# A change to a kernel

A Trainium2 kernel in raw Bass. Each change is traced through the code before it is run; then its result is given, and at the end why.

## The inputs

From the reference program:

~~~python
kernel_name = 'mk_gps_d2_gnn_r8_9f1b54'
~~~

The reference program's inputs, by name, type and shape:

~~~text
x: float32 [6250, 256]
src: int32 [206250]
dst: int32 [206250]
edge_type_16: int32 [206250]
L0_gnn_W: float32 [256, 256]
L0_gnn_attn_l: float32 [1, 8, 32]
L0_gnn_attn_r: float32 [1, 8, 32]
L0_gnn_bias: float32 [256]
L0_mix_Wqkv: float32 [256, 768]
L0_mix_Wproj: float32 [256, 256]
L0_mix_bproj: float32 [256]
L0_mix_ln_g: float32 [256]
L0_mix_ln_b: float32 [256]
L0_mix_Wg1: float32 [256, 64]
L0_mix_bg1: float32 [64]
L0_mix_Wg2: float32 [64, 256]
L0_mix_bg2: float32 [256]
L0_ffn_gamma: float32 [256]
L0_ffn_beta: float32 [256]
L0_ffn_Wr: float32 [256, 8]
L0_ffn_br: float32 [8]
L0_ffn_W1: float32 [8, 256, 512]
L0_ffn_b1: float32 [8, 512]
L0_ffn_W2: float32 [8, 512, 256]
L0_ffn_b2: float32 [8, 256]
L1_gnn_basis: float32 [8, 256, 256]
L1_gnn_comp: float32 [16, 8]
L1_gnn_root: float32 [256, 256]
L1_gnn_bias: float32 [256]
L1_mix_Wq: float32 [256, 256]
L1_mix_Wkv: float32 [512, 256]
L1_mix_Wproj: float32 [256, 256]
L1_mix_bproj: float32 [256]
L1_ffn_router_w: float32 [8, 256]
L1_ffn_w1: float32 [8, 256, 256]
L1_ffn_b1: float32 [8, 256]
L1_ffn_w2: float32 [8, 256, 256]
L1_ffn_b2: float32 [8, 256]
~~~

## The kernel

This version passes the check below. Parts that the changes do not touch are left out, as marked.

~~~python
from contextlib import ExitStack, contextmanager
import concourse.bass as bass
from concourse import mybir
P = 128
G = 8
R = 7
LAG = 4
GE = G * P
C = 256
KC = C // P
HEADS = 8
D = C // HEADS
REL = 16
NE = 8
U = 4
AHEAD = 3
BASE = 6
HW = D + 1
HC1 = HEADS * HW
HROW = HC1 + HEADS
# ... lines 21 to 32 left out
ds = bass.ds
# ... lines 34 to 74 left out
def normalise_stats(nc, name, src, mean, rstd, eps, NB, twice=False, width=C, rstd_twice=None, six=None):
# ... lines 76 to 79 left out
    with ExitStack() as c:
# ... lines 81 to 84 left out
        spread = c.enter_context(nc.sbuf_tensor(name + "_spread", [P, n, NB], F32))
        root = c.enter_context(nc.sbuf_tensor(name + "_root", [P, n, NB], F32))
        var_ready = c.enter_context(nc.semaphore(name + "_var_ready"))
        root_ready = c.enter_context(nc.semaphore(name + "_root_ready"))
# ... lines 89 to 117 left out
def opening(nc, z, S, k, mean, rstd, rstd2, ratio, wqc):
# ... lines 119 to 125 left out
    with ExitStack() as c:
        sem = c.enter_context(semaphores(nc, "op_"))
        sb = lambda n, s, d=F32: c.enter_context(nc.sbuf_tensor("op_" + n, s, d))
# ... lines 129 to 163 left out
        row = sb("row", [P, 2, HROW])
# ... lines 165 to 168 left out
        of_bounds, of_weights, of_late, made, cvt, tab, tab2, tab3, ended = (sem(x) for x in (
            "of_bounds", "of_weights", "of_late", "made", "cvt", "tab", "tab2", "tab3", "ended"))
        held, used, begun = (sem(x) for x in ("held", "used", "begun"))
        x_in = [sem(f"x_in{q}") for q in range(len(spans))]
        ready, folding, folded, var_ready, root_ready, scaled = (sem(x) for x in (
            "ready", "folding", "folded", "var_ready", "root_ready", "scaled"))
        staged, turned, back, both, kept, rowed = (sem(x) for x in (
            "staged", "turned", "back", "both", "kept", "rowed"))
        stored = [sem("stored0"), sem("stored1")]
        turns_out = [sem(f"turns_out{u}") for u in range(4)]
        ints, others = hold[:, 0:z.COLS], hold[:, z.COLS:2 * z.COLS]
        turns = hold[:, 0:2 * z.ROWS * GE].rearrange("p (q n) -> p q n", q=2)
        with nc.Block() as block:
# ... lines 182 to 233 left out
            def _(p):
# ... lines 235 to 238 left out
                p.memset(k.ones[:], 1.0)
                p.iota(limit[:], [[0, 1]], base=0, channel_multiplier=P,
# ... lines 241 to 245 left out
                p.iota(iotas[:], [[1, P]], base=0, channel_multiplier=0)
                p.iota(k.pair_group[:], [[1, nch * P]], base=0, channel_multiplier=0)
                p.iota(gid[:], [[P, nch]], base=0, channel_multiplier=1,
                       allow_small_or_imprecise_dtypes=True)
                p.iota(blockno[:], [[1, NB - 1]], base=1, channel_multiplier=0,
                       allow_small_or_imprecise_dtypes=True)
                p.iota(place_i[:], [[0, 1]], base=0, channel_multiplier=1)
                p.iota(k.place[:], [[0, 1]], base=0, channel_multiplier=1,
                       allow_small_or_imprecise_dtypes=True).then_inc(made, 1)
                p.wait_ge(ready, 1)
# ... lines 256 to 263 left out
            def _(act):
# ... lines 265 to 276 left out
                for b in range(NB):
# ... lines 278 to 280 left out
                    act.activation(kn[:, b * C:(b + 1) * C], psK[:, b % 2, 0:C], ACT.Identity, scale=ratio[:, b:b + 1]
# ... lines 282 to 319 left out
            def _(v):
                v.memset(st[:], 1.0).then_inc(ready, 1)
# ... lines 322 to 332 left out
                def stats(q):
# ... lines 334 to 345 left out
                    for n, (more, least) in enumerate(scales):
                        v.tensor_scalar(spread[:, n, lo:hi], tmp[:, 2, lo:hi], more / C, least, ALU.mult, ALU.add)
                    v.drain()
                    for n, (more, least) in enumerate(scales):
# ... lines 350 to 369 left out
                v.tensor_copy(k.iota[:], iotas[:])
# ... lines 371 to 377 left out
                for b in range(NB):
# ... lines 379 to 384 left out
                    v.tensor_scalar(row[:, u, HC1:HROW], psH[:, u, C:C + HEADS], share, None, ALU.mult)
                    v.tensor_scalar(row[:, u, 0:HC1].rearrange("p (h w) -> p h w", w=HW)[:, :, 0:D],
# ... lines 387 to 412 left out
                    if b == rows_at:
                        v.wait_ge(held, 16)
                        v.tensor_tensor(hold[:], hold[:], parts[:].to_broadcast([P, z.CHUNKS * GE]), ALU.bitwise_and)
# ... lines 416 to 418 left out
                        v.tensor_scalar(k.pair_node[:], blocks[:], float(P), None, ALU.mult)
                        v.tensor_tensor(k.pair_group[:], k.pair_group[:], k.pair_block[:], ALU.subtract)
                        v.drain()
                        v.tensor_scalar(k.pair_group[:], k.pair_group[:], z.NGT - 1, None, ALU.min)
# ... lines 423 to 435 left out
        lowed, low_turned, low_known, low_spread, topped, top_turned, known, normed, normed_too, less, powered, summed = (
            sem(x) for x in ("lowed", "low_turned", "low_known", "low_spread", "topped", "top_turned", "known",
                             "normed", "normed_too", "less", "powered", "summed"))
        psC = psH
        types = hold[:, 0:z.COLS]
        with nc.Block() as block:
            @block.gpsimd
            def _(p):
                for b in range(NB):
                    if b % 3 == 2:
                        continue
                    if b >= 4:
                        p.wait_ge(summed, b - 3)
# ... lines 449 to 473 left out
            def _(pe):
# ... lines 475 to 484 left out
                pe.matmul(psT[:, 0, 0:2], k.ones[0:1, :], lowest[:], start=True, stop=True).then_inc(low_spread, 1)
                for b in range(NB):
# ... lines 487 to 495 left out
                    t.then_inc(summed, 1)
            @block.vector
            def _(v):
# ... lines 499 to 502 left out
                for kc in range(KC):
                    o = v.tensor_scalar(kcol[:, kc, :], k.ones[:], top[:, kc:kc + 1], None, ALU.mult)
# ... lines 505 to 513 left out
                for b in range(NB):
                    if b >= 4:
                        v.wait_ge(summed, b - 3)
# ... lines 517 to 521 left out
                    if b == 1:
                        v.wait_ge(low_spread, 1)
                        v.tensor_copy(k.least[:, 0:1], psT[:, 0, 0:1])
                        v.tensor_scalar(k.least[:, 1:2], psT[:, 0, 1:2], -1.0, None, ALU.mult)
                    if b == 4:
                        v.tensor_scalar(starts[:], starts[:], -BIG, None, ALU.mult).then_inc(begun, 1)
                    if b == 8:
                        v.wait_ge(held, 80)
                        v.tensor_copy(k.dstf[:], ints)
# ... lines 531 to 535 left out
        step, worked = sem("step"), sem("worked")
# ... lines 537 to 576 left out
def mix_out(nc, z, k, S, wqc, ratio):
# ... lines 578 to 581 left out
    with ExitStack() as c:
        sem = c.enter_context(semaphores(nc, "mo_"))
        sb = lambda n, s, d=F32: c.enter_context(nc.sbuf_tensor("mo_" + n, s, d))
# ... lines 585 to 593 left out
        bias = sb("bias", [P, 2, C])
# ... lines 595 to 602 left out
        of_first, of_weights, prepared, halved, joined, turned_bias, curve_ready, hidden, gelu, gated, sig, timed, projected, added, biased = (
            sem(x) for x in ("of_first", "of_weights", "prepared", "halved", "joined", "turned_bias", "curve_ready", "hidden", "gelu", "gated", "sig",
                             "timed", "projected", "added", "biased"))
        x_in = [sem(f"x_in{i}") for i in range(NQ)]
        saved = [sem(f"saved{u}") for u in range(4)]
# ... lines 608 to 610 left out
        loads = [(g2[:], S["L0_mix_Wg2"]),
                 (wp[:], rows_of(S["L0_mix_Wproj"])), (bias[:, 0, :], S["L0_mix_bproj"].partition_broadcast(P)),
                 (bias[:, 1, :], S["L0_gnn_bias"].partition_broadcast(P))]
# ... lines 614 to 619 left out
        with nc.Block() as block:
# ... lines 621 to 642 left out
            def _(p):
                p.wait_ge(joined, 1)
                for b in range(NB + 8):
                    if b % 8 == 2 and b // 8 < R:
                        fetch(p, k, k.h_dram, k.src_at, k.ring, k.gathered, b // 8)
                    if b < NB:
                        p.tensor_tensor(rows(b), rows(b), bias[:, 0, :], ALU.add).then_inc(biased, 1)
# ... lines 650 to 653 left out
            def _(act):
                def curve(i):
                    act.wait_ge(hidden, i + 1)
                    act.activation(hid[:, i % 2, 0:size(i)], psG[:, i % 2, 0:size(i)], ACT.Gelu, bias=bg[:, 0:1]
# ... lines 658 to 660 left out
                for i in range(NQ):
                    if i + 1 < NQ:
                        curve(i + 1)
                    for m in range(KC):
# ... lines 665 to 667 left out
                        act.activation(gate[:, m, 0:size(i)], psV[:, m, 0:size(i)], ACT.Tanh, bias=half[:, m:m + 1],
                                       scale=0.5).then_inc(sig, 1)
# ... lines 670 to 723 left out
            def _(v):
# ... lines 725 to 740 left out
                v.tensor_tensor(bias[:, 0, :], bias[:, 0, :], bias[:, 1, :], ALU.add).then_inc(joined, 1)
# ... lines 742 to 753 left out
def report_groups(nc, z, block, k, gathered, ready, room, freed, start, flags=None, flagged=None):
    @block.sync
    def _(sp):
# ... lines 757 to 766 left out
        for g in range(z.NGT):
# ... lines 768 to 771 left out
            sp.sem_inc(ready, 1)
            past = g - LAG
            if past >= 0:
                pair = sp.value_load(k.last_pair[0:1, past:past + 1], min_val=1, max_val=z.T)
                sp.wait_ge(freed, pair + start)
                sp.sem_inc(room, 1)
                if flags is not None and past % G == G - 1 and past // G + 2 < batches:
                    flags_of(past // G + 2)
def fetch(p, k, table, rows, ring, gathered, g):
    for j in range(G):
        p.indirect_dma_start(ring[:, (g % R) * G + j, :], None, table,
                             bass.IndirectOffsetOnAxis(ap=rows[:, g * G + j:g * G + j + 1], axis=0)
                             ).then_inc(gathered[g % R], 16)
def gather_groups(nc, z, block, k, table, rows, ring, gathered, room, go, begun=0):
    @block.gpsimd
    def _(p):
        for g in range(begun, z.NG):
            if g >= R:
                p.wait_ge(room, g - R + 1)
            p.sem_inc(go, 1)
            fetch(p, k, table, rows, ring, gathered, g)
class Ahead:
    def __init__(self, eng, c, name, table, lo, n, most):
        self.eng, self.table, self.lo, self.n, self.most = eng, table, lo, n, most
        self.regs = [c.enter_context(eng.register(f"{name}{q}")) for q in range(n)]
    def load(self, t):
        self.eng.load(self.regs, self.table[0:1, ds(t + self.lo, self.n)])
        self.values = [self.eng.snap(r, min_val=0, max_val=self.most) for r in self.regs]
    def at(self, d):
        return self.values[d - self.lo]
def one_of(eng, table, t, most):
    return eng.value_load(table[0:1, ds(t, 1)], min_val=0, max_val=most)
def done(t):
    return t + BASE + 1
def start_at(eng, value, *sems):
    for s in sems:
        eng.sem_inc(s, value)
def attention(nc, z, k, S, early):
    NB = z.NB
    with ExitStack() as c:
        sem = c.enter_context(semaphores(nc, "ga_"))
        sb = lambda n, s, d=F32: c.enter_context(nc.sbuf_tensor("ga_" + n, s, d))
        attend(nc, z, k, S)
        early.close()
        rows = k.xb[:].rearrange("p (b f) -> p b f", f=XW)
        heads = rows[:, :, 0:HC1].rearrange("p b (h w) -> p b h w", w=HW)
# ... lines 818 to 822 left out
        with nc.Block() as block:
            restored = [sem(f"restored{q}") for q in range(len(parts))]
# ... lines 825 to 830 left out
            def _(v):
# ... lines 832 to 834 left out
                for q, (lo, hi) in enumerate(parts):
                    n = hi - lo
                    v.drain()
                    v.tensor_tensor(mean[:, 0:n, :].rearrange("p b (h d) -> p b h d", d=D), heads[:, lo:hi, :, 0:D],
                                    rden[:, lo:hi, :].unsqueeze(3).to_broadcast([P, n, HEADS, D]), ALU.mult)
                    v.drain()
                    v.wait_ge(restored[q], 16)
                    v.tensor_tensor(rows[:, lo:hi, 0:C], mean[:, 0:n, :], xs[:, lo:hi, :], ALU.add)
def numbers(nc, k, sem, psN):
    with nc.Block() as block:
        @block.tensor
        def _(pe):
            pe.matmul(psN[:, 0:P], k.ones[0:1, :], k.iota[0:1, :], start=True, stop=True)
def spread_nodes(pe, k, psB, g, half):
    return pe.matmul(psB[:, half * 512:(half + 1) * 512], k.pick[:, ds(g % 64, 1)].to_broadcast([P, P]),
                     k.node_rows[:, ds(g // 64 * GE + half * 512, 512)], start=True, stop=True)
def attend(nc, z, k, S):
    A2 = 2 * HEADS
# ... lines 853 to 858 stand in the diff
        ring = k.ring
        flags = sb("flags", [GH, 2 * G * P], BF16)
        hot = sb("hot", [P, U, G, P])
        hot_t = sb("hot_t", [P, 2, GE], BF16)
        sta = sb("sta", [P, G, HEADS])
        scan = sb("scan", [GH, P])
        apart = sb("apart", [P, GE], BF16)
        here = sb("here", [P, z.NCH * P])
        ends = sb("ends", [P, G, HEADS])
        peaks = sb("peaks", [P, 2, G, HEADS], BF16)
        red = sb("red", [P, HEADS])
        both = sb("both", [P, 2, 2, G + 1, HEADS])
        own = sb("own", [P, HEADS])
        theirs = sb("theirs", [P, G, HEADS])
        split = sb("split", [P, z.NB * HEADS * PARTS], BF16)
        bent = sb("bent", [P, 2, G + 1, HEADS])
        arg = sb("arg", [P, 2, G + 1, HEADS])
        msg = sb("msg", [P, 2, G, MROW])
        psN = c.enter_context(nc.psum_tensor("ga_psN", [P, 512], F32))
        psW = c.enter_context(nc.psum_tensor("ga_psW", [P, 512], F32))
        psB = c.enter_context(nc.psum_tensor("ga_psB", [P, GE], F32))
# ... lines 880 to 885 stand in the diff
            "ready", "room", "go", "pe_go", "staged", "turned", "scanned", "spread", "spent", "marked"))
        shifts, args, weights, messages, summed, faded = (
            sem(x) for x in ("shifts", "args", "weights", "messages", "summed", "faded"))
        fading = sb("fading", [P, 2, HEADS])
        psQ_v = psI[:, 2 * P:2 * P + GH].rearrange("p (j h) -> p j h", j=G)
# ... lines 891 to 897 stand in the diff
                rows = k.a12[:].rearrange("p (b a) -> p b a", a=A2)
                left = msg[:].rearrange("p u j f -> p (u j f)")[:, 0:z.NB * HEADS].rearrange("p (b h) -> p b h", h=HEADS)
                parts = split[:].rearrange("p (b h a) -> p b h a", h=HEADS, a=PARTS)
                v.tensor_scalar(rows[:, :, 0:HEADS], rows[:, :, HEADS:], 0.0, k.least[:, 0:1], ALU.mult, ALU.add)
                v.tensor_copy(parts[:, :, :, 2], rows[:, :, HEADS:])
                v.drain()
                v.tensor_copy(parts[:, :, :, 0], rows[:, :, 0:HEADS])
                v.tensor_tensor(left, rows[:, :, HEADS:], parts[:, :, :, 2], ALU.subtract)
                v.drain()
                v.tensor_tensor(parts[:, :, :, 1], rows[:, :, 0:HEADS], parts[:, :, :, 0], ALU.subtract)
                v.tensor_copy(parts[:, :, :, 3], left)
                v.drain()
                v.tensor_tensor(parts[:, :, :, 4], left, parts[:, :, :, 3], ALU.subtract)
                v.tensor_scalar(here[:], k.pair_node[:], k.place[:, 0:1], -1.0, ALU.add, ALU.mult)
        numbers(nc, k, sem, psN)
        with nc.Block() as block:
            report_groups(nc, z, block, k, gathered, ready, room, messages, BASE - 1, flags, flagged)
            gather_groups(nc, z, block, k, k.h_dram, k.src_at, ring, gathered, room, go, R)
            def slot(g):
                return (g % R) * G
            @block.scalar
# ... lines 919 to 924 stand in the diff
                        cols = k.xb[:, ds(b * XW + h * HW, HW)]
                        o = act.activation(cols, cols, ACT.Identity, scale=fading[:, u % 2, h:h + 1])
                    o.then_inc(faded, 1)
                def step(t, u, group, block_no):
                    early = isinstance(t, int)
                    now = t + BASE if early else act.snap(t + BASE)
                    if not early or t >= 1:
                        act.wait_ge(messages, now)
                        act.nop()
                        fade(t - 1, u + 1, block_no)
                    if not early or t + 1 >= 0:
                        act.wait_ge(args, now)
                        act.nop()
                        act.activation(w[:, (u + 1) % 2, 0:G, :], arg[:, (u + 1) % 2, 0:G, :], ACT.Exp).then_inc(weights, 1)
# ... lines 939 to 951 stand in the diff
                        act.drain()
                        act.activation(hot_t[:, (u + 3) % 2, :], apart[:], ACT.Relu, bias=k.ones[:, 0:1], scale=-1.0
# ... lines 954 to 964 stand in the diff
                pe.sem_inc(turned, BASE - 5)
                pe.sem_inc(summed, BASE)
                pe.sem_inc(spread, BASE - 4)
                def sum_up(t, u, part):
                    for j in part:
                        o = pe.matmul(psS[:, u % 2, 0:MROW], hot[:, u, j, :], msg[:, u % 2, j, :],
                                      start=j == 0, stop=j == G - 1)
                    return o
                def step(t, u, group, block_no):
                    early = isinstance(t, int)
                    now = t + BASE if early else pe.snap(t + BASE)
                    n0, n2, n3, n4 = (not early or t + q >= 0 for q in (0, 2, 3, 4))
                    if n0:
                        pe.wait_ge(messages, now)
                        sum_up(t, u, range(0, G // 2))
                    if n3:
                        pe.wait_ge(spent, now)
                        spread_nodes(pe, k, psB, group(3), 0)
                        spread_nodes(pe, k, psB, group(3), 1).then_inc(spread, 1)
                    if n2:
                        pe.wait_ge(shifts, now)
                        for j in range(G):
                            pe.matmul(psL_v[:, j, :, :], hot_t[:, u % 2, j * P:(j + 1) * P],
# ... lines 988 to 993 stand in the diff
                                pe.matmul(psX_v[:, j, :], ones, peaks[:, q, j, :], start=q == 0, stop=q == 1)
                    if n4:
                        pe.wait_ge(scanned, now)
                        pe.sem_inc(pe_go, 1)
                        pe.transpose(psI[:, 2 * P:2 * P + GH], scan[:], k.ident[0:GH, 0:GH])
                    pe.wait_ge(staged, now)
                    pe.sem_inc(pe_go, 1)
                    pe.transpose(psI[0:GH, 0:P], sta[:].rearrange("p j h -> p (j h)"), k.ident[:]).then_inc(turned, 1)
                    if n0:
                        sum_up(t, u, range(G // 2, G)).then_inc(summed, 1)
                for t in range(-5, U):
                    step(t, t % U, lambda d: one_of(pe, k.pair_group, max(t + d, 0), z.NGT - 1),
                         lambda d: one_of(pe, k.pair_block, max(t + d, 0), z.NB - 1))
                with pe.Fori(1, z.T // U) as i, ExitStack() as held:
                    groups = Ahead(pe, held, "pe_g", k.pair_group, 3, U, z.NGT - 1)
# ... lines 1009 to 1014 left out
            def _(v):
                v.sem_inc(shifts, BASE - 3)
                v.sem_inc(marked, BASE - 4)
                v.sem_inc(scanned, BASE - 5)
                v.sem_inc(args, BASE - 2)
                v.sem_inc(messages, BASE - 1)
                def fade(t, u, b):
                    heads = k.xb[:, ds(b * XW, HC1)].rearrange("p (h w) -> p h w", w=HW)
                    v.tensor_tensor(heads, heads, fading[:, u % 2, :].unsqueeze(2).to_broadcast([P, HEADS, HW]),
# ... lines 1024 to 1027 left out
                def step(t, u, group, block_no):
                    early = isinstance(t, int)
                    now = t + BASE if early else v.snap(t + BASE)
                    n0, n1, n2, n3 = (not early or t + q >= 0 for q in (0, 1, 2, 3))
                    before = not early or t >= 1
# ... lines 1033 to 1039 left out
                    v.wait_ge(turned, now)
                    if n3:
                        lasts = k.last[:, ds(group(3) * G, G)].unsqueeze(2).to_broadcast([P, G, HEADS])
# ... lines 1043 to 1051 left out
                    if n1:
                        v.tensor_tensor(both[:, s1, 0, 0:G, :], ring[:, ds(slot(group(1)), G), HC1:HROW], theirs[:],
# ... lines 1054 to 1057 left out
                    if n2:
                        v.scalar_tensor_tensor(own[:], red[:], k.least[:, 0:1], tops[:, 0:HEADS], ALU.add, ALU.max)
                        v.tensor_tensor(both[:, s2, 0, G, :], tops[:, 0:HEADS], tops[:, HEADS:], ALU.add)
                    v.drain()
                    if n1:
                        v.scalar_tensor_tensor(bent[:], both[:, s1, :, :, :], SLOPE, both[:, s1, :, :, :], ALU.mult,
                                               ALU.max)
                    if n2:
                        v.tensor_copy(pieces[:, :, 0], own[:])
                    v.drain()
                    if n2:
                        v.tensor_tensor(pieces[:, :, 1], own[:], pieces[:, :, 0], ALU.subtract).then_inc(shifts, 1)
                    if n1:
                        v.tensor_tensor(arg[:, s1, :, :], bent[:, 0, :, :], bent[:, 1, :, :], ALU.subtract).then_inc(args, 1)
                    if n0:
# ... lines 1073 to 1080 stand in the diff
                    if before:
                        v.wait_ge(faded, now)
                        add_up(t - 1, u + 1, block_no(-1))
                    if n1:
                        g = group(1)
                        v.tensor_tensor(msg[:, s1, :, HC1:], psN[:, 0:REL].unsqueeze(1).to_broadcast([P, G, REL]),
                                        k.etf[:, ds(g * G, G)].unsqueeze(2).to_broadcast([P, G, REL]), ALU.is_equal)
                        v.wait_ge(weights, now)
                        v.scalar_tensor_tensor(
                            msg[:, s1, :, 0:HC1].rearrange("p j (h w) -> p j h w", w=HW),
                            w[:, s1, 0:G, :].unsqueeze(3).to_broadcast([P, G, HEADS, HW]), MOST,
                            ring[:, ds(slot(g), G), 0:HC1].rearrange("p j (h w) -> p j h w", w=HW),
                            ALU.min, ALU.mult).then_inc(messages, 1)
                for t in range(-4, U):
                    step(t, t % U, lambda d: one_of(v, k.pair_group, max(t + d, 0), z.NGT - 1),
                         lambda d: one_of(v, k.pair_block, max(t + d, 0), z.NB - 1))
                with v.Fori(1, z.T // U) as i, ExitStack() as held:
                    groups = Ahead(v, held, "dve_g", k.pair_group, 1, U + 3, z.NGT - 1)
# ... lines 1099 to 1105 left out
                fade(t, t, one_of(v, k.pair_block, t, z.NB - 1))
                v.drain()
                v.wait_ge(summed, t + 1 + BASE)
                add_up(t, t, one_of(v, k.pair_block, t, z.NB - 1))
class Later:
    pass
def relation_rows(nc, z, k, S, late):
# ... lines 1113 to 1115 left out
    with ExitStack() as c:
        sem = c.enter_context(semaphores(nc, "rr_"))
        sb = lambda n, s, d=F32: c.enter_context(nc.sbuf_tensor("rr_" + n, s, d))
# ... lines 1119 to 1124 left out
        bias = sb("bias", [P, 2, C])
# ... lines 1126 to 1141 left out
        of_keys, of_basis, of_late, ready, staged, turned, back, keyed, floored, powered, kept_keys, summed = (
            sem(x) for x in ("of_keys", "of_basis", "of_late", "ready", "staged", "turned", "back", "keyed",
                             "floored", "powered", "kept_keys", "summed"))
        saved = [sem("saved0"), sem("saved1")]
        late_loads = [
            (wv[:], rows_of(S["L1_mix_Wv_t"])), (wp[:], rows_of(S["L1_mix_Wproj_t"])),
            (late.wq[:], rows_of(S["L1_mix_Wq_t"])), (late.root[:], rows_of(S["L1_gnn_root"])),
            (bias[:, 0, :], S["L1_gnn_bias"].partition_broadcast(P)),
            (bias[:, 1, :], S["L1_mix_bproj"].partition_broadcast(P))]
        with nc.Block() as block:
# ... lines 1152 to 1168 left out
            def _(p):
                start_at(p, BASE, staged)
                p.wait_ge(ready, 1)
                for b in range(NB):
                    p.wait_ge(summed, done(b - 4))
# ... lines 1174 to 1176 left out
            def _(act):
                start_at(act, BASE, back, powered)
                def turn(b, u):
# ... lines 1180 to 1183 left out
                    act.nop()
                    act.copy(xt[:, u % 2, :], psT[:, u % 2, 0:C]).then_inc(back, 1)
                def raise_up(b, u):
                    act.wait_ge(floored, done(b))
                    act.nop()
                    act.activation(low[:, u % 2, :], low[:, u % 2, :], ACT.Exp).then_inc(powered, 1)
                def step(b, u):
                    turn(b + 2, u + 2)
                    raise_up(b + 1, u + 1)
# ... lines 1193 to 1198 left out
            def _(pe):
                start_at(pe, BASE, turned, keyed, summed)
                pe.wait_ge(ready, 1)
# ... lines 1202 to 1217 left out
                def context(b, u, last=False):
# ... lines 1219 to 1222 left out
                    t.then_inc(summed, 1)
                def step(b, u):
                    turn(b + 2, u + 2)
                    key(b + 1, u + 1)
                    context(b, u)
# ... lines 1228 to 1236 left out
            def _(v):
                start_at(v, BASE, floored, kept_keys)
                v.memset(zero[:], 0.0)
                v.memset(st[:], 1.0).then_inc(ready, 2)
# ... lines 1241 to 1255 left out
                def keep(b):
                    u = b % 2
                    v.wait_ge(powered, done(b))
                    v.wait_ge(summed, done(b - 2))
# ... lines 1260 to 1277 left out
        freed, parts, parts_in, step, worked = (sem(x) for x in (
            "freed", "parts", "parts_in", "step", "worked"))
        stored = [sem("stored0"), sem("stored1")]
        placed = [sem("placed0"), sem("placed1")]
        psD = psK
        with nc.Block() as block:
            @block.scalar
            def _(act):
                act.sem_inc(parts_in, 2)
                def body(b, u, i, last):
                    for q in range(YP):
# ... lines 1289 to 1292 left out
                        act.nop()
# ... lines 1294 to 1296 left out
            def _(pe):
                start_at(pe, BASE, freed)
                def body(b, u, i):
# ... lines 1300 to 1306 left out
                    pe.sem_inc(freed, 1)
# ... lines 1308 to 1336 left out
            def _(v):
                v.tensor_copy(cs[:], psC[:, :, 0:C + 2])
                v.drain()
                for kc in range(KC):
                    o = v.tensor_scalar(kcol[:, kc, :], k.ones[:], cs[:, kc, C:C + 1], None, ALU.mult)
# ... lines 1342 to 1355 left out
                v.tensor_tensor(bias[:, 0, :], bias[:, 0, :], bias[:, 1, :], ALU.add)
                v.tensor_scalar(share[:], rows[:, :, HC1:], 1.0, None, ALU.max)
                v.scalar_tensor_tensor(k.src_at[:], k.src_at[:], float(REL), k.etf[:], ALU.mult, ALU.add)
                v.drain()
                v.tensor_tensor(rows[:, :, 0:C], rows[:, :, 0:C], bias[:, 0, :].unsqueeze(1).to_broadcast([P, NB, C]),
# ... lines 1361 to 1386 left out
def relations(nc, z, k, S, late):
    NB = z.NB
    with ExitStack() as c:
        sem = c.enter_context(semaphores(nc, "rg_"))
        sb = lambda n, s, d=F32: c.enter_context(nc.sbuf_tensor("rg_" + n, s, d))
        ring = sb("ring", [P, R * G, C])
        hot = sb("hot", [P, 2, G, P])
# ... lines 1394 to 1402 left out
        psN = c.enter_context(nc.psum_tensor("rg_psN", [P, 512], F32))
# ... lines 1404 to 1407 left out
        gathered = [sem(f"gathered{s}") for s in range(R)]
        ready, room, go, spread, spent, looked, weighted, summed = (
            sem(x) for x in ("ready", "room", "go", "spread", "spent", "looked", "weighted", "summed"))
        placed, queried, floored, powered, scaled, turned, back, out, added = (sem("q_" + x) for x in (
# ... lines 1412 to 1414 left out
        w = psN[:, 2 * P:2 * P + G]
        iota = psN[:, 0:P].unsqueeze(1).to_broadcast([P, G, P])
        numbers(nc, k, sem, psN)
# ... lines 1418 to 1420 left out
        with nc.Block() as block:
            report_groups(nc, z, block, k, gathered, ready, room, summed, BASE)
            gather_groups(nc, z, block, k, k.y_dram, k.src_at, ring, gathered, room, go)
            @block.scalar
            def _(act):
                def body(i):
# ... lines 1427 to 1429 left out
                    act.nop()
                    act.activation(low[:], low[:], ACT.Exp).then_inc(powered, 1)
                    act.wait_ge(turned, i)
                    act.nop()
                    act.copy(xq[:], psE[:, 0:C]).then_inc(back, 1)
                act.sem_inc(out, 1)
# ... lines 1436 to 1438 left out
            def _(pe):
                pe.sem_inc(looked, BASE - 2)
                pe.sem_inc(summed, BASE)
                pe.sem_inc(spread, BASE - 4)
# ... lines 1443 to 1449 left out
                def turn(i):
                    pe.wait_ge(scaled, i)
                    pe.sem_inc(go, 1)
# ... lines 1453 to 1464 left out
                def step(t, u, group, block_no, mine, i=None):
                    early = isinstance(t, int)
                    now = t + BASE if early else pe.snap(t + BASE)
                    if i is not None and u == 3:
                        turn(i)
                    if not early or t >= 0:
                        pe.wait_ge(weighted, now)
                        pe.wait_ge(ready, mine + 1)
                        rows = ring[:, ds((mine % R) * G, G), :]
                        for j in range(G):
                            o = pe.matmul(psS[:, u % 2, 0:C], hot_w[:, u % 2, j, :], rows[:, j, :],
                                          start=j == 0, stop=j == G - 1)
                        o.then_inc(summed, 1)
                    if i is not None and u == 0:
                        query(i)
                    if not early or t + 2 >= 0:
                        for j in range(G):
                            o = pe.matmul(psL_v[:, u % 2, j, :, :], hot_t[:, u % 2, j * P:(j + 1) * P],
                                          share[:, ds(block_no(2) * 3 * REL, 3 * REL)], start=True, stop=True)
                        o.then_inc(looked, 1)
                    if i is not None and u == 3:
                        finish(i)
                    if not early or now > 0:
                        pe.wait_ge(spent, now)
                    spread_nodes(pe, k, psB, group(4), 0)
                    spread_nodes(pe, k, psB, group(4), 1).then_inc(spread, 1)
                for t in range(-4, U):
                    step(t, t % U, lambda d: one_of(pe, k.pair_group, t + d, z.NGT - 1),
                         lambda d: one_of(pe, k.pair_block, t + d, z.NB - 1),
                         one_of(pe, k.pair_group, t, z.NGT - 1) if t >= 0 else None)
                for lo, hi, more in ((1, last, True), (last, full, False)):
                    with pe.Fori(lo, hi) as i, ExitStack() as held:
                        groups = Ahead(pe, held, f"per_g{lo}_", k.pair_group, 4, U, z.NGT - 1)
# ... lines 1498 to 1500 left out
                        for u in range(U):
                            step(i * U + u, u, lambda d: groups.at(u + d), lambda d: blocks.at(u + d),
                                 one_of(pe, k.pair_group, i * U + u, z.NGT - 1), i if more else None)
            @block.vector
            def _(v):
                v.sem_inc(weighted, BASE - 1)
                v.sem_inc(spent, BASE - 4)
                v.sem_inc(added, 1)
# ... lines 1509 to 1525 left out
                def scale(i):
                    q = qf[:].rearrange("p (h d) -> p h d", d=D)
                    v.tensor_tensor(q, q, den[:].unsqueeze(2).to_broadcast([P, HEADS, D]), ALU.mult
# ... lines 1529 to 1534 left out
                def step(t, u, group, block_no, i=None, more=False, late_add=False):
                    early = isinstance(t, int)
                    now = t + BASE if early else v.snap(t + BASE)
                    n1, n2, n3 = (not early or t + q >= 0 for q in (1, 2, 3))
                    if n1:
                        v.wait_ge(looked, now)
                        if more and u == 1:
                            floor(i)
                        v.tensor_tensor(picked[:], psL_v[:, (u + 1) % 2, :, :, :],
                                        rel[:, (u + 1) % 2, :, :].unsqueeze(2).to_broadcast([P, G, 3, REL]), ALU.mult)
                        v.scalar_tensor_tensor(
                            hot[:, (u + 1) % 2, :, :], iota, k.pair_node[:, ds(t + 1, 1)],
                            k.dstf[:, ds(group(1) * G, G)].unsqueeze(2).to_broadcast([P, G, P]), ALU.add, ALU.is_equal)
                    if more and u == 1:
                        query(i)
                    if more and u == 2:
                        gather(i)
                    v.drain()
                    if n1:
                        v.tensor_reduce(w, picked[:].rearrange("p j q r -> p j (q r)"), AX.X, ALU.add)
                    if n2:
                        v.tensor_tensor(rel[:, u % 2, :, :], psN[:, 0:REL].unsqueeze(1).to_broadcast([P, G, REL]),
                                        k.etf[:, ds(group(2) * G, G)].unsqueeze(2).to_broadcast([P, G, REL]),
                                        ALU.is_equal)
                    if more and u == 1:
                        measure(i)
                    if more and u == 2:
                        bound(i)
                    if not early or t >= 1:
                        v.wait_ge(summed, now)
                        add_up(t - 1, u + 1, block_no(-1))
                    if late_add and u == 0:
                        add(i)
                    v.drain()
                    if more and u == 2:
                        scale(i)
                    if n1:
                        v.tensor_tensor(hot_w[:, (u + 1) % 2, :, :], hot[:, (u + 1) % 2, :, :], w.unsqueeze(2).to_broadcast([P, G, P]),
                                        ALU.mult).then_inc(weighted, 1)
                    if n3:
                        v.wait_ge(spread, now)
                        v.tensor_scalar(hot_t[:, (u + 3) % 2, :], psB[:], k.pair_node[:, ds(t + 3, 1)], k.place[:, 0:1],
                                        ALU.subtract, ALU.is_equal).then_inc(spent, 1)
                for t in range(-3, U):
                    step(t, t % U, lambda d: one_of(v, k.pair_group, max(t + d, 0), z.NGT - 1),
                         lambda d: one_of(v, k.pair_block, max(t + d, 0), z.NB - 1))
                for lo, hi, more, late_add in ((1, 2, True, False), (2, last, True, True), (last, last + 1, False, True),
                                               (last + 1, full, False, False)):
                    with v.Fori(lo, hi) as i, ExitStack() as held:
                        groups = Ahead(v, held, f"rel_g{lo}_", k.pair_group, 1, U + 1, z.NGT - 1)
# ... lines 1585 to 1591 left out
                v.wait_ge(summed, t + 1 + BASE)
                add_up(t, t, one_of(v, k.pair_block, t, z.NB - 1))
# ... lines 1594 to 1618 left out
        sb = lambda n, s, d=F32: c.enter_context(nc.sbuf_tensor(name + n, s, d))
# ... lines 1620 to 1622 left out
def route(nc, z, k, name, plan, mean, rstd, routed, br, gamma, beta, probs, weights, loaded):
    NB = z.NB
    with ExitStack() as c:
        sem = c.enter_context(semaphores(nc, name + "r_"))
        sb = lambda n, s, d=F32: c.enter_context(nc.sbuf_tensor(name + n, s, d))
# ... lines 1628 to 1636 left out
        both = sb("both", [P, NB, NE])
# ... lines 1638 to 1654 left out
        got, staged, turned, back, logits, e_arg, e_done, chosen, counted = (sem(x) for x in (
# ... lines 1656 to 1662 left out
        with nc.Block() as block:
# ... lines 1664 to 1670 left out
            def _(act):
                start_at(act, BASE, back)
                act.wait_ge(got, 16 * len(loads))
                def body(b, u, i, last):
                    act.wait_ge(turned, done(b))
                    act.wait_ge(logits, done(b - 2))
                    act.nop()
                    for kc in range(KC):
# ... lines 1679 to 1681 left out
                        else:
                            o = act.activation(*x, ACT.Identity, bias=cols[:, 1, kc:kc + 1],
                                               scale=cols[:, 0, kc:kc + 1])
# ... lines 1685 to 1687 left out
                act.nop()
                act.activation(ex[:], ex[:], ACT.Exp).then_inc(e_done, 1)
            @block.tensor
            def _(pe):
                start_at(pe, BASE, turned, logits)
# ... lines 1693 to 1711 left out
                pe.matmul(psA[:, 0:NB * NE], k.ones[:], flat(both), start=True, stop=True).then_inc(counted, 1)
            @block.vector
            def _(v):
                start_at(v, BASE, staged)
# ... lines 1716 to 1724 left out
                wide = lambda t: t.unsqueeze(2).to_broadcast([P, NB, NE])
                number = k.iota[:, 0:NE].unsqueeze(1).to_broadcast([P, NB, NE])
# ... lines 1727 to 1729 left out
                if br is not None:
                    v.tensor_tensor(lg[:], psG_v, brow[:].unsqueeze(1).to_broadcast([P, NB, NE]), ALU.add)
# ... lines 1732 to 1746 left out
                for q in range(2):
# ... lines 1748 to 1756 left out
                    v.tensor_tensor(one[:, q, :, :], number, wide(who[:]), ALU.is_equal)
# ... lines 1758 to 1784 left out
                for q, (lo, hi) in enumerate(plan.blocks):
                    v.tensor_tensor(full[:, :, 0:hi - lo],
                                    count[:, q, :].unsqueeze(2).to_broadcast([P, NE, hi - lo]),
                                    k.iota[:, 0:hi - lo].unsqueeze(1).to_broadcast([P, NE, hi - lo]), ALU.is_gt)
# ... lines 1789 to 1816 left out
def experts(nc, z, k, name, mean, rstd, w1d, b1d, w2d, b2d, routed, br, gamma, beta, tokens, probs, six=None, result=None):
# ... lines 1818 to 1820 left out
    with ExitStack() as c:
        sem = c.enter_context(semaphores(nc, name))
        sb = lambda n, s, d=F32: c.enter_context(nc.sbuf_tensor(name + n, s, d))
# ... lines 1824 to 1835 left out
        loaded, written = sem("loaded"), sem("written")
# ... lines 1837 to 1849 left out
        got, rowed, turned, back, hidden, summed, curved, h_turned, h_back, outs, y_made, mixed = (
            sem(n) for n in ("got", "rowed", "turned", "back", "hidden", "summed", "curved", "h_turned", "h_back",
                             "outs", "y_made", "mixed"))
        sent, x_in, y_out, y_in = ([sem(f"{n}{u}") for u in range(4)] for n in ("sent", "x_in", "y_out", "y_in"))
# ... lines 1854 to 1858 left out
        with nc.Block() as block:
# ... lines 1860 to 1873 left out
                    def step(i, u):
                        load(loads_of, i, u)
                        if not is_first(i, LAG):
                            store(stores_of, i - LAG, (u - LAG) % 4)
# ... lines 1878 to 1914 left out
            def _(act):
# ... lines 1916 to 1929 left out
                def curve(i, u):
                    act.wait_ge(summed, done(i))
# ... lines 1932 to 1938 left out
                def step(j, u):
                    turned_x(j + 2, u + 2)
                    curve(j + 1, u + 1)
                    turned_h(j, u)
# ... lines 1943 to 1950 left out
            def _(pe):
# ... lines 1952 to 1962 left out
                def hide(i, u):
                    e = expert(pe, i)
                    pe.wait_ge(back, done(i))
                    pe.wait_ge(summed, done(i - 2))
# ... lines 1967 to 1985 left out
                def step(j, u):
                    turn_x(j + 2, u + 2)
                    hide(j + 1, u + 1)
                    turn_h(j, u)
                    if not is_first(j, 1):
                        out(j - 1, u - 1)
# ... lines 1992 to 2003 left out
            def _(v):
# ... lines 2005 to 2014 left out
                def bias_h(i, u):
# ... lines 2016 to 2018 left out
                    v.tensor_tensor(hid[:, u % 2, :], psH[:, u % 2, 0:HID], b1[:, ds(e * HID, HID)], ALU.add
                                    ).then_inc(summed, 1)
# ... lines 2021 to 2042 left out
                def step(j, u):
                    bias_h(j + 1, u + 1)
                    if not is_first(j, 1):
                        bias_y(j - 1, u - 1)
# ... lines 2047 to 2065 left out
def graph_network(nc, S, out):
# ... lines 2067 to 2070 left out
    with ExitStack() as c:
        sb = lambda n, s, d=F32: c.enter_context(nc.sbuf_tensor(n, s, d))
        k.xb = sb("xb", [P, NB * XW])
        k.ident = sb("ident", [P, P])
        k.iota = sb("iota", [P, P])
        k.ones = sb("ones", [P, P])
        k.before = sb("before", [P, P])
# ... lines 2078 to 2082 left out
        k.dstf = sb("dstf", [P, z.COLS])
# ... lines 2084 to 2086 left out
        k.pair_group = sb("pair_group", [1, z.NCH * P], I32)
        k.pair_node = sb("pair_node", [P, z.NCH * P])
# ... lines 2089 to 2106 left out
        k.least = held.enter_context(nc.sbuf_tensor("least", [P, 2], F32))
        k.last = held.enter_context(nc.sbuf_tensor("last", [P, z.COLS], BF16))
        with nc.sbuf_tensor("wqc", [P, KC, C], F32) as wqc:
            opening(nc, z, S, k, mean, rstd, rstd2, ratio, wqc)
            early = ExitStack()
            ahead = early.enter_context(semaphores(nc, "gf_"))
            k.gathered = [ahead(f"gathered{s}") for s in range(R)]
            k.ring = early.enter_context(nc.sbuf_tensor("ga_ring", [P, R * G, HROW], F32))
# ... lines 2115 to 2118 left out
        with nc.sbuf_tensor("six", [P, NB, 6], F32) as six:
# ... lines 2120 to 2137 left out
def _layouts(x, src, dst, edge_type_16, w):
# ... lines 2139 to 2141 left out
    far = 1 << 20
# ... lines 2143 to 2186 left out
    S = {"n_edges": src.shape[0]}
    for name, a in arrays.items():
        S[name] = nc.dram_tensor(name, a.shape, _mybir.dt.from_np(a.dtype), kind="ExternalInput").ap()
# ... lines 2190 to 2193 left out
~~~

## The check

Each version is built for the chip and then run in the instruction-level simulator with its race detector on. The run must end, and the outputs must be finite and agree with the reference within bounds. A version can fail by a data race, a semaphore race, a deadlock, NaN or inf, wrong values, a read of memory that it has not written, or a refusal by the build. The simulator fills memory that was never written with NaN and refuses most reads of bytes that still belong to an earlier tile.

## Change 1, to the kernel above

~~~diff
--- before.py
+++ after.py
@@ -853,6 +853,8 @@
     PARTS = 5
     LW = HEADS * PARTS
     GH = G * HEADS
+    PART = 2
+    VG = G - PART
     with ExitStack() as c:
         sem = c.enter_context(semaphores(nc, "ga_"))
         sb = lambda n, s, d=F32: c.enter_context(nc.sbuf_tensor("ga_" + n, s, d))
@@ -880,6 +882,9 @@
         psI = c.enter_context(nc.psum_tensor("ga_psI", [P, 512], F32))
         psX = c.enter_context(nc.psum_tensor("ga_psX", [P, 512], F32))
         psS = c.enter_context(nc.psum_tensor("ga_psS", [P, 2, 512], F32))
+        far = sb("far", [P, PART])
+        apart_e = sb("apart_e", [P, PART, P], BF16)
+        marked_too = sem("m_marked_too")
         gathered = k.gathered
         flagged = [sem(f"flagged{s}") for s in range(2)]
         ready, room, go, pe_go, staged, turned, scanned, spread, spent, marked = (sem("m_" + x) for x in (
@@ -891,7 +896,7 @@
         psX_v = psX[:, 0:GH].rearrange("p (j h) -> p j h", j=G)
         psL_v = psX[:, P:P + G * LW].rearrange("p (j h a) -> p j h a", j=G, a=PARTS)
         w = psW[:, 0:2 * (G + 1) * HEADS].rearrange("p (u j h) -> p u j h", u=2, j=G + 1)
-        iota = psN[:, 0:P].unsqueeze(1).to_broadcast([P, G, P])
+        iota = psN[:, 0:P].unsqueeze(1).to_broadcast([P, VG, P])
         with nc.Block() as block:
             @block.vector
             def _(v):
@@ -919,6 +924,7 @@
             def _(act):
                 act.sem_inc(weights, BASE - 2)
                 act.sem_inc(spent, BASE - 3)
+                act.sem_inc(marked_too, BASE - 4)
                 act.sem_inc(faded, BASE)
                 def fade(t, u, b):
                     for h in range(HEADS):
@@ -939,13 +945,24 @@
                         if not early or t >= 1:
                             act.wait_ge(faded, now)
                         act.activation(fading[:, (u + 1) % 2, :], arg[:, (u + 1) % 2, G, :], ACT.Exp)
-                    act.wait_ge(ready, group + 1)
+                    act.wait_ge(ready, group[0] + 1)
                     if not early or now > 0:
                         act.wait_ge(turned, now)
                     act.nop()
-                    act.activation(sta[:], ring[:, ds(slot(group), G), HC1:HROW], ACT.Identity, bias=k.least[:, 1:2]
+                    act.activation(sta[:], ring[:, ds(slot(group[0]), G), HC1:HROW], ACT.Identity, bias=k.least[:, 1:2]
                                    ).then_inc(staged, 1)
                     if not early or t + 3 >= 0:
+                        if not early or t >= 0:
+                            act.wait_ge(summed, now)
+                        act.nop()
+                        act.activation(far[:], k.dstf[:, ds(group[1] * G + VG, PART)], ACT.Identity,
+                                       bias=k.pair_node[:, ds(t + 3, 1)], scale=-1.0)
+                        act.drain()
+                        for q in range(PART):
+                            act.activation(apart_e[:, q, :], psN[:, 0:P], ACT.Square, bias=far[:, q:q + 1])
+                        act.drain()
+                        act.activation(hot[:, (u + 3) % U, VG:G, :], apart_e[:], ACT.Relu, bias=k.ones[:, 0:1],
+                                       scale=-1.0).then_inc(marked_too, 1)
                         act.wait_ge(spread, now)
                         act.nop()
                         act.activation(apart[:], psB[:], ACT.Square, bias=here[:, ds(t + 3, 1)])
@@ -954,11 +971,12 @@
                                        ).then_inc(spent, 1)
                 most = z.NGT - 1
                 for t in range(-5, U):
-                    step(t, t % U, one_of(act, k.pair_group, t + 5, most),
+                    step(t, t % U, (one_of(act, k.pair_group, t + 5, most), one_of(act, k.pair_group, max(t + 3, 0), most)),
                          one_of(act, k.pair_block, t - 1, z.NB - 1) if t >= 1 else None)
                 with act.Fori(1, z.T // U) as i:
                     for u in range(U):
-                        step(i * U + u, u, one_of(act, k.pair_group, i * U + (u + 5), most),
+                        step(i * U + u, u, (one_of(act, k.pair_group, i * U + (u + 5), most),
+                                            one_of(act, k.pair_group, i * U + (u + 3), most)),
                              one_of(act, k.pair_block, i * U + (u - 1), z.NB - 1))
             @block.tensor
             def _(pe):
@@ -988,6 +1006,7 @@
                                       split[:, ds(block_no(2) * LW, LW)], start=True, stop=True)
                     if n3:
                         pe.wait_ge(marked, now)
+                        pe.wait_ge(marked_too, now)
                         for j in range(G):
                             ones = hot[:, (u + 3) % U, j, :].bitcast(BF16).rearrange("p (n h) -> p n h", h=2)[:, :, 1]
                             for q in range(2):
@@ -1073,8 +1092,8 @@
                         v.wait_ge(summed, now)
                     if n3:
                         v.scalar_tensor_tensor(
-                            hot[:, (u + 3) % U, :, :], iota, k.pair_node[:, ds(t + 3, 1)],
-                            k.dstf[:, ds(group(3) * G, G)].unsqueeze(2).to_broadcast([P, G, P]), ALU.add, ALU.is_equal
+                            hot[:, (u + 3) % U, 0:VG, :], iota, k.pair_node[:, ds(t + 3, 1)],
+                            k.dstf[:, ds(group(3) * G, VG)].unsqueeze(2).to_broadcast([P, VG, P]), ALU.add, ALU.is_equal
                         ).then_inc(marked, 1)
                     v.tensor_tensor_scan(scan[:], flags[:, ds((group(4) % (2 * G)) * P, P)], psI[0:GH, 0:P], -BIG,
                                          ALU.add, ALU.max).then_inc(scanned, 1)
~~~

### Trace

1. The hunks in order.
- Constants `PART = 2`, `VG = 6`.
- New SBUF tiles `far` [128, 2] fp32 and `apart_e` [128, 2, 128] bf16; new semaphore `marked_too`.
- `iota`, the view of `psN[:, 0:P]`, broadcasts to 6 groups instead of 8.
- ScalarE opens with `act.sem_inc(marked_too, BASE - 4)`, value 2.
- ScalarE `step`: `group` becomes a pair. When `t + 3 >= 0` it waits on `summed` (for t >= 0), writes `far`, reads `psN[:, 0:P]` twice into `apart_e`, writes `hot[:, (u + 3) % U, 6:8, :]` and increments `marked_too`.
- Both ScalarE loops load a second group index, at `t + 3`.
- TensorE waits on `marked_too` after `marked`.
- VectorE writes only `hot[:, (u + 3) % U, 0:6, :]`, still reading `iota` from `psN`.

2. Values. `numbers` writes `psN[p, n] = n` through `k.ones[0:1, :]` and `k.iota[0:1, :]`, in an earlier block. `far = pair_node - dstf`. `apart_e = (n + pair_node - dstf)^2`, and `Relu(1 - apart_e)` is 1 where `n + pair_node == dstf` and 0 for any other integer. Squares of at least 1 stay at least 1 in bf16. This matches the VectorE form `ALU.add, ALU.is_equal`. TensorE reads the upper half-word of each fp32 of `hot` as bf16, and 1.0 and 0.0 give 1.0 and 0.0. The arithmetic agrees.

3. Operands. `far` is written from fp32 SBUF with a [128, 1] bias. The Square reads fp32 PSUM and writes bf16 SBUF, which ScalarE may do. The Relu writes [128, 2, 128] fp32 from [128, 2, 128]. `far` and `apart_e` are written in each step before they are read, with `act.drain()` between each writer and reader. Growth is 8 + 512 bytes per partition; the total cannot be formed from the printed lines. Each unrolled step holds one more loaded index and the `t + 3` offset that `here` already uses. Nothing printed forces a refusal.

4. Count of `marked_too`. It starts at 2, and ScalarE steps t = -3, -2, ... add one each, so after ScalarE step t it is t + 6. TensorE step t waits for `now = t + 6`: 3 at t = -3, 6 at t = 0, 16 at t = 10. The wait is met by ScalarE step t, which wrote slot `(u + 3) % 4`, the slot TensorE then reads as `ones`. The last trips of both loops end at the same t, so the final wait is met. Could the increment of step t + 1 pass the wait of step t? ScalarE step t + 1 first waits `turned >= t + 7`. `turned` starts at 1 and TensorE steps from -5 add one, so after step t it is t + 7. That transpose follows the `marked_too` wait of TensorE step t. The increments stay one per wait.

5. Reuse of the `hot` slot. Slot `(t + 3) % 4` equals `(t - 1) % 4`, last read by `sum_up` of TensorE step t - 1. `summed` starts at 6 and after step s is s + 7, so `act.wait_ge(summed, now)` with t + 6 names step t - 1, whose last matmul covers `range(G // 2, G)`, groups 6 and 7 included. At t = 0 the start value meets the wait and slot 3 has no earlier reader. For t = -3..-1 slots 0..2 are fresh. The `ones` read of the same slot, in TensorE step t - 4, comes earlier among matmuls, and the Trainium skill, "PSUM — Partial Sum Buffer", states that matmuls start and complete in program order. The later `sum_up` read in step t + 3 lies behind the `marked_too` wait of step t. VectorE and ScalarE write disjoint group ranges of the slot. This hazard is closed.

6. Deadlock. ScalarE step t needs `turned` and `summed` from TensorE step t - 1, increments `staged` before the new code, increments `marked_too`, and only then waits on `spread`. TensorE step t increments `spread` before it waits on `marked_too`. TensorE step t - 1 needs only step t - 1 work from ScalarE and `messages >= t + 5` from VectorE step t - 2. No cycle forms.

7. Bank of `psN`. `psN` is [128, 512] fp32, 2 KiB per partition, one whole bank over all four quadrants. In the printed lines of the passing `attend` loop only VectorE reads it: `iota` for `hot`, and `psN[:, 0:REL]` for `msg[:, s1, :, HC1:]`. The change adds `act.activation(apart_e[:, q, :], psN[:, 0:P], ACT.Square, ...)`. The Trainium skill, "PSUM — Partial Sum Buffer", states that two engines on one bank and quadrant at once collide, and that a ScalarE read against a VectorE read counts. Does any wait separate these reads?

8. First trip, t = -3, `now = 3`. ScalarE waits `ready`, `turned >= 3`, then skips the `summed` wait and reads `psN`. VectorE step -3 waits `turned >= 3`, skips `summed` because n0 is false, and reads `iota` for `hot`. Both are released by the transpose of TensorE step -4. ScalarE waits on no VectorE semaphore here: `messages` needs t >= 1 and `args` needs t >= -1. VectorE lines 1033 to 1051 are partly left out. A wait there on a ScalarE increment after the `psN` reads would concern `spent`, which TensorE consumes, and `marked_too` is named only by TensorE in the diff. The two reads are unordered.

9. Middle trip, t = 10, `now = 16`. ScalarE waits `args >= 16`, incremented by VectorE step 10 just before `v.wait_ge(summed, now)` and the `hot` write. After `weights`, `staged` and `summed >= 16`, ScalarE reads `psN`. VectorE, released by the same `summed` value, reads `iota`, then waits `faded >= 16`, which ScalarE raised before its `psN` reads, and reads `psN[:, 0:REL]`. `marked` goes only to TensorE. Neither VectorE read is ordered against the ScalarE reads, and the same holds on the last trip. The conflict recurs in every step.

10. Neighbours on ScalarE. `far` of step t + 1 is written after the drain that followed the Square reads of step t, and `apart_e` is rewritten after the `act.drain()` behind the `apart` Square. The `psB` read keeps its `spread` wait. The second `one_of` reads `pair_group` at t + 3, below the t + 5 already read. No fault arises there.

11. Weighing. Counts, slot reuse and values close. The remaining fault is the pair of unordered reads of the `psN` bank by ScalarE and VectorE, with no semaphore between them on any schedule, first at t = -3. The doubt is whether the detector reports a read against a read in one bank; the Trainium skill does not say how the simulator treats it, though the hardware rule counts it as a collision. The forecast is a PSUM bank conflict, reported as a data race.

Verdict before the run: it fails with a data race (chance of passing: 27 in 100).

### Result

The version failed with a data race.

~~~text
PsumBankConflict: PSUM bank conflict (core 0): DVE READ(ga_psN) and the earlier Activation READ(ga_psN) both use PSUM bank 0, partitions 0-31, and nothing orders them: the earlier instruction is Activation instruction #195 and engine DVE is only synchronized with Activation instructions through #191.
Prior Instruction I-11980 : ACT Activation out=[dt.bfloat16@ga_apart_e_set+128:[[256, 128], [1, 128]]] in=[dt.float32@ga_psN_set:[[512, 128], [1, 128]], dt.float32@ga_far_set+1:[[2, 128], [1, 1]], 1, 0] func=ActivationFunctionType.Square 
Current Instruction I-14893 : DVE TensorScalarPtr out=[dt.float32@ga_hot_set:[[4096, 128], [1, 768]]] in=[dt.float32@ga_psN_set:[[512, 128], [0, 6], [1, 128]], dt.float32@pair_node_set:[[384, 128], [1, 1]], dt.float32@dstf_set:R[DVE_tmp_14898][[1624, 128], [1, 6], [0, 128]]] op0=AluOpType.add reverse0=False op1=AluOpType.is_equal reverse1=False apply_transpose=False is_tensor_scalar_addr=False is_scalar_tensor_tensor=True is_tensor_tensor_scan=False negate_second_output=False  update:S[ga_m_marked]++1
~~~

## Trying a fix

Step 8 found it at t = -3: Activation #195 is the `q = 1` Square (`ga_apart_e` at +128); the DVE instruction writes `ga_hot` slot 0, synchronized only through #191. ScalarE needs the numbers outside `psN`; SBUF `k.iota` holds them on every partition, without another wait.

~~~diff
--- before.py
+++ after.py
@@ -960,5 +960,5 @@
                         act.drain()
                         for q in range(PART):
-                            act.activation(apart_e[:, q, :], psN[:, 0:P], ACT.Square, bias=far[:, q:q + 1])
+                            act.activation(apart_e[:, q, :], k.iota[:], ACT.Square, bias=far[:, q:q + 1])
                         act.drain()
                         act.activation(hot[:, (u + 3) % U, VG:G, :], apart_e[:], ACT.Relu, bias=k.ones[:, 0:1],
~~~

With `k.iota` as the Square input, ScalarE leaves the `psN` bank and only VectorE reads it in the printed loop. The values 0 to 127 come from `iotas`, copied in an earlier block, and `numbers` reads the same tile. No count or space changes. The risk is a left-out rewrite of `k.iota`, or a second fault hidden behind the early stop; both look small, since later `route` code still reads `k.iota` on all partitions. Chance of passing: 88 in 100.

The patched version passed the check.

The pass confirms that the reported conflict is gone, and that no second fault in the hunks of change 1 showed in this run; the patched version was not run on a chip. The patch cures the fault, since ScalarE no longer reads the `psN` bank in the printed loop. It adds no wait and gives up no part of the change: groups 6 and 7 of `hot` stay on ScalarE.

## Why change 1 failed

The deciding rule is that of the Trainium skill, "PSUM — Partial Sum Buffer": two engines may not use one bank and quadrant at once, read against read included. Before the change, no printed ScalarE line of `attend` touched `psN`, so the VectorE reads had no partner. By that page a chip is harmed whenever the reads overlap: a collision error, status 1004, and mostly wrong data (not run).

The trace in hindsight. Step 7 decided it by finding the new ScalarE reader of the bank; step 8 showed the missing order on the trip that failed, and step 9 on a later one. One sentence of step 6 is false: TensorE step t - 1 does not need only ScalarE work and `messages`, since it also waits on `shifts`, `marked` and `scanned`, which VectorE step t - 1 raises. Its conclusion stands, as the patched version keeps the same waits and ran to its end.

The result settles the doubt of step 11: the detector reports a read against a read in one bank. It also bears out step 8's first trip: the VectorE operand `pair_node` carries no offset, so `t + 3` is 0. ScalarE cannot be past t = -3 there, because its next step needs a transpose that waits for this instruction's `marked`. Steps 7 and 8 rested partly on left-out VectorE lines, and step 3 on an unformed space total; the build accepted the kernel. The second unordered read in step 9, `psN[:, 0:REL]`, loses its ScalarE partner in the patched version.

To carry over. When part of a VectorE job moves to ScalarE and both still touch one PSUM bank and quadrant, look for a wait that orders the two accesses, since accesses by two engines there collide when they overlap in time, reads included. A constant that also lies in SBUF can be read from there.
